# A change to a kernel

A Trainium2 kernel in raw Bass. Each change is traced through the code before it is run; then its result is given, and at the end why.

## The inputs

From the reference program:

~~~python
kernel_name = 'mk_decoder_postln_d2_seqx_r8_086ed8'
~~~

The reference program's inputs, by name, type and shape:

~~~text
x: float32 [32, 56, 128]
ctx_1024: float32 [32, 1500, 128]
L0_attn_wq: float32 [128, 128]
L0_attn_bq: float32 [128]
L0_attn_wk: float32 [128, 128]
L0_attn_bk: float32 [128]
L0_attn_wv: float32 [128, 128]
L0_attn_bv: float32 [128]
L0_attn_wo: float32 [128, 128]
L0_attn_bo: float32 [128]
L0_xattn_Wk: float32 [128, 128]
L0_xattn_Wv: float32 [128, 128]
L0_xattn_bv: float32 [128]
L0_xattn_Wq: float32 [128, 128]
L0_xattn_bq: float32 [128]
L0_xattn_Wo: float32 [128, 128]
L0_xattn_bo: float32 [128]
L0_ffn_w_up: float32 [8, 512, 128]
L0_ffn_w_down: float32 [8, 128, 512]
L0_ffn_b_up: float32 [8, 512]
L0_ffn_b_down: float32 [8, 128]
L0_ffn_w_router: float32 [8, 128]
L1_attn_ln_g: float32 [128]
L1_attn_ln_b: float32 [128]
L1_attn_mix_w: float32 [128, 1, 3]
L1_attn_mix_b: float32 [128]
L1_attn_Wi: float32 [128, 128]
L1_attn_bi: float32 [128]
L1_attn_Wsin: float32 [128, 32]
L1_attn_bsin: float32 [32]
L1_attn_Wd: float32 [128, 32]
L1_attn_bd: float32 [32]
L1_attn_Wsel: float32 [128, 32]
L1_attn_bsel: float32 [32]
L1_attn_Wso: float32 [32, 128]
L1_attn_bso: float32 [128]
L1_attn_Wg: float32 [128, 128]
L1_attn_bg: float32 [128]
L1_attn_Wout: float32 [128, 128]
L1_attn_bout: float32 [128]
L1_xattn_ln_gamma: float32 [128]
L1_xattn_ln_beta: float32 [128]
L1_xattn_w_q: float32 [128, 1024]
L1_xattn_w_kv: float32 [128, 2048]
L1_xattn_w_out: float32 [1024, 128]
L1_xattn_b_out: float32 [128]
L1_xattn_gate: float32 [1]
L1_ffn_shared_gate: float32 [256, 128]
L1_ffn_shared_up: float32 [256, 128]
L1_ffn_shared_down: float32 [128, 256]
L1_ffn_gate_w: float32 [8, 128, 256]
L1_ffn_up_w: float32 [8, 128, 256]
L1_ffn_down_w: float32 [8, 256, 128]
L1_ffn_router_w: float32 [8, 128]
L1_ffn_routing_bias: float32 [8]
~~~

## The kernel

This version passes the check below. Parts that the changes do not touch are left out, as marked.

~~~python
from contextlib import ExitStack
import numpy as np
import concourse.bass as bass
from concourse import mybir
fp32 = mybir.dt.float32
fp32r = mybir.dt.float32r
u32 = mybir.dt.uint32
fp16 = mybir.dt.float16
ALU = mybir.AluOpType
ACT = mybir.ActivationFunctionType
AX = mybir.AxisListType
B, S, D = 32, 56, 128
SP = 64
PAIRS = B // 2
CK = 4
CHUNKS = PAIRS // CK
CB = 2 * CK
CT = CB * S
C, KT, KP = 1500, 12, 125
CP = KT * 128
# ... lines 21 to 25 left out
def this(i, n=1, per=1):
    return i * per + (per + n)
def last(i, n=1, per=1):
    return i * per + n
class Core:
    def __init__(self, nc, ctx, dram):
        self.nc, self.ctx, self.dram = nc, ctx, dram
        self.used = []
    def sb(self, ctx, name, shape, dt=fp32):
        return ctx.enter_context(self.nc.sbuf_tensor(name, shape, dt))
# ... lines 36 to 49 left out
def setup_phase(k):
    nc, d = k.nc, k.dram
    with ExitStack() as ctx:
# ... lines 53 to 61 left out
        def _(sp):
            for name, dst in k.loads:
                sp.dma_start(dst, d[name]).then_inc(k.weights_loaded, 16)
            sp.dma_start(k.x_feat[:, :, :], d["xT"]).then_inc(x_loaded, 16)
            sp.wait_ge(pads_zeroed, 1)
            for h in range(2):
                sp.dma_start(k.x_tok[h * SP:h * SP + S, :, :], d["x_pairs"][h]).then_inc(x_loaded, 16)
            sp.wait_ge(x_loaded, 3 * 16)
# ... lines 70 to 72 left out
            def step(instruction):
                nonlocal n
                n += 1
                instruction.then_inc(consts_built, 1)
# ... lines 77 to 131 left out
def open_sems(engine, per, *sems):
    for s in sems:
        engine.sem_inc(s, per)
class Tail:
# ... lines 136 to 192 left out
    def vector_moments(self, dve, i, p):
# ... lines 194 to 197 left out
        dve.sem_inc(self.aggregating, 1)
# ... lines 199 to 207 left out
    def vector_normalise(self, dve, i, p):
        nc = self.k.nc
        dve.wait_ge(self.rstd_ready, this(i, p + 1, self.per))
        if self.final:
            nc.vector.tensor_scalar(self.k.x_tok[:, bass.ds(i * self.per + p, 1), :], self.r[:, p:p + 1, :],
# ... lines 213 to 220 left out
    def vector_inner_moments(self, dve, i, p):
# ... lines 222 to 225 left out
        dve.sem_inc(self.aggregating, 1)
# ... lines 227 to 241 left out
    def pool_store(self, pool, i, p):
        pool.wait_ge(self.xn_ready, this(i, p + 1, self.per))
        pool.sem_inc(self.storing, 1)
        pool.tensor_copy(self.k.x_tok[:, bass.ds(i * self.per + p, 1), :], self.xn[:, p:p + 1, :])\
# ... lines 246 to 249 left out
    def scalar_store(self, act, i, p, bank):
# ... lines 251 to 256 left out
        dst = k.x_feat[:, bass.ds(2 * (i * self.per + p), 2), :]
# ... lines 258 to 266 left out
    def vector_logits(self, dve, i, p, bank):
        dve.wait_ge(self.logits_ready, this(i, p + 1, self.per))
        self.k.nc.vector.tensor_copy(self.k.logits[:, bass.ds(i * self.per + p, 1), :],
                                     bank.unsqueeze(1)).then_inc(self.logits_kept, 1)
class PairSteps:
# ... lines 272 to 275 left out
    def count(self, i, s, lag):
        pairs = s - lag + 1
        if isinstance(i, int):
            pairs = max(min(pairs, PAIRS - i * self.PER), -i * self.PER)
        return this(i, pairs, self.PER)
    def pair(self, i, s, stage):
        d = s - self.lag[stage]
        if isinstance(i, int) and not 0 <= i * self.PER + d < PAIRS:
            return None
        return i + d // self.PER, d % self.PER
    def run(self, engine, step):
# ... lines 287 to 289 left out
        with engine.Fori(self.fill // PER, PAIRS // PER) as i:
            for s in range(PER):
                step(i, s)
        for s in range(PAIRS, PAIRS + max(self.lag.values())):
            step(s // PER, s % PER)
def self_attention_phase(k):
# ... lines 296 to 299 left out
    with ExitStack() as ctx:
# ... lines 301 to 327 left out
        def _(sp):
            for name, dst in k.late_loads:
                sp.dma_start(dst, k.dram[name]).then_inc(late_weights_loaded, 16)
            for p in range(2):
                sp.dma_start(k.ctxT[:, p, :, :], k.dram["ctxT"][2 * p:2 * p + 2, :, :].rearrange("b d c -> d b c"))\
                    .then_inc(k.ctxT_loaded[p], 16)
                sp.dma_start(k.ctxN[:, p, :, :], k.dram["ctxN"][2 * p:2 * p + 2, :, :, :].rearrange("b q t d -> q b (t d)"))\
                    .then_inc(k.ctxN_loaded[p], 16)
            sp.wait_ge(late_weights_loaded, 16 * len(k.late_loads))
        @block.gpsimd
        def _(pool):
            open_sems(pool, PER, xbo_ready, keys_ready)
            t.open_pool(pool)
            def step(i, s):
                at = pair(i, s, "norm")
                if at:
                    t.pool_store(pool, *at)
                at = pair(i, s, "project")
                if at:
                    j, p = at
                    pool.wait_ge(k_kept, this(j, p + 1, PER))
                    pool.wait_ge(scores_ready, last(j, p + 1, PER))
                    for half in range(2):
                        done = pool.tensor_tensor(kexp[:, p, half, :, :],
                                                  kf[:, p, half, :].unsqueeze(1).to_broadcast([128, H0, S]),
                                                  k.head_mask[:, :].unsqueeze(2).to_broadcast([128, H0, S]), ALU.mult)
                    done.then_inc(keys_ready, 1)
                at = pair(i, s, "attend")
                if at:
                    j, p = at
                    pool.wait_ge(t.r_ready, last(j, p + 1, PER))
                    pool.tensor_tensor(xbo[:, p:p + 1, :], k.x_tok[:, bass.ds(j * PER + p, 1), :],
                                       k.bo_row0[:, :].unsqueeze(1), ALU.add).then_inc(xbo_ready, 1)
                at = pair(i, s, "output")
                if at:
                    t.pool_rstd(pool, *at)
            steps.run(pool, step)
        @block.tensor
        def _(pe):
# ... lines 367 to 369 left out
            def step(i, s):
                at = pair(i, s, "project")
                if at:
                    j, p = at
                    x = k.x_feat[:, bass.ds(2 * (j * PER + p), 2), :]
# ... lines 375 to 435 left out
        def _(dve):
# ... lines 437 to 439 left out
            def step(i, s):
# ... lines 441 to 444 left out
                if at:
# ... lines 446 to 448 left out
                    nc.vector.tensor_tensor(sm[:, p, :, :].rearrange("p (a h) s -> p a h s", a=2),
                                            psum[:, 0:2, 0:8 * S].rearrange("p a (h s) -> p a h s", h=8),
                                            k.window_mask[:, :].unsqueeze(1).unsqueeze(1)
# ... lines 452 to 455 left out
                    nc.vector.tensor_tensor(sm[:, p, :, :], sm[:, p, :, :],
                                            mx[:, p, :].unsqueeze(2).to_broadcast([128, H0, S]),
                                            ALU.subtract).then_inc(shifted, 1)
                at = pair(i, s, "transpose")
                if at:
# ... lines 461 to 467 left out
                    nc.vector.tensor_tensor(vexp[:, p, :, :],
                                            psum[0:2 * S, 2, 0:2 * D].rearrange("p (b d) -> p b d", b=2),
                                            k.value_mask[0:2 * S, :, :, :].rearrange("p a c j -> p (a c j)")
                                            .unsqueeze(1).to_broadcast([2 * S, 2, D]), ALU.mult).then_inc(v_kept, 1)
# ... lines 472 to 480 left out
                if at:
# ... lines 482 to 485 left out
                    nc.vector.tensor_tensor(on[:, p, :].rearrange("p (h d) -> p h d", h=H0),
                                            psum[:, 6, 0:128].rearrange("p (h d) -> p h d", h=H0),
                                            rinv[:, p, :].unsqueeze(2).to_broadcast([128, H0, DH0]),
# ... lines 489 to 491 left out
        def _(act):
# ... lines 493 to 495 left out
            def step(i, s):
                at = pair(i, s, "project")
                if at:
                    j, p = at
                    act.wait_ge(kq_ready, this(j, p + 1, PER))
                    act.wait_ge(keys_ready, last(j, p + 1, PER))
                    nc.scalar.activation(kf[:, p, :, :], psum[:, 3, 0:2 * S].rearrange("p (b s) -> p b s", b=2),
                                         ACT.Identity, bias=k.bk0[:, :]).then_inc(k_kept, 1)
                    act.wait_ge(scores_ready, last(j, p + 1, PER))
                    nc.scalar.activation(qs[:, p, :, 0:S], psum[:, 3, 2 * S:4 * S].rearrange("p (b s) -> p b s", b=2),
                                         ACT.Identity, bias=k.bq0_scaled[:, :], scale=DH0 ** -0.5).then_inc(q_kept, 1)
                at = pair(i, s, "output")
                if at:
                    j, p = at
                    act.wait_ge(oT_ready, this(j, p + 1, PER))
                    act.wait_ge(y_ready, last(j, p + 1, PER))
                    nc.scalar.activation(oT[:, p, :], psum[:, 7, 0:128], ACT.Identity, bias=k.bv0[:, :])\
                        .then_inc(oT_kept, 1)
                at = pair(i, s, "scores")
                if at:
                    j, p = at
                    act.wait_ge(v_ready, last(j, p + 1, PER))
                    nc.scalar.activation(xdup[:, p, :, :, :], k.x_feat[:, bass.ds(2 * (j * PER + p), 2), :]
                                         .unsqueeze(2).to_broadcast([128, 2, 2, S]), ACT.Copy).then_inc(xdup_ready, 1)
                at = pair(i, s, "transpose")
                if at:
                    j, p = at
                    act.wait_ge(prT_ready, this(j, p + 1, PER))
                    act.wait_ge(o_ready, last(j, p + 1, PER))
                    nc.scalar.activation(prT[:, p, :, :].rearrange("p (a h) s -> p a (h s)", a=2),
                                         psum[0:2 * S, 4:6, :], ACT.Copy).then_inc(prT_kept, 1)
                at = pair(i, s, "norm")
                if at:
                    t.scalar_store(act, *at, psum[:, 7, 256:384])
                at = pair(i, s, "scores")
                if at:
                    j, p = at
                    act.wait_ge(shifted, this(j, p + 1, PER))
                    act.wait_ge(prT_ready, last(j, p + 1, PER))
                    act.wait_ge(sum_ready, last(j, p + 1, PER))
                    nc.scalar.activation(pr[:, p, :, :], sm[:, p, :, :], ACT.Exp).then_inc(exp_ready, 1)
            steps.run(act, step)
def context_attention_phase(k):
# ... lines 539 to 542 left out
    with ExitStack() as ctx:
# ... lines 544 to 547 left out
        ctxT, ctxN, ctxT_loaded, ctxN_loaded = k.ctxT, k.ctxN, k.ctxT_loaded, k.ctxN_loaded
# ... lines 549 to 557 left out
        tops = k.sb(ctx, "ca_tops", [128, PAIRS])
# ... lines 559 to 567 left out
        def _(sp):
            def load_T(i, p):
                sp.wait_ge(scores_ready, last(i, p + 1, PER))
                sp.wait_ge(top_ready, last(i, p + 1, PER))
                sp.dma_start(ctxT[:, p, :, :],
                             k.dram["ctxT"][bass.ds(4 * i + 2 * p, 2), :, :].rearrange("b d c -> d b c"))\
                    .then_inc(ctxT_loaded[p], 16)
            def load_N(i, p):
                sp.wait_ge(pv_ready, last(i, p + 1, PER))
                sp.dma_start(ctxN[:, p, :, :],
                             k.dram["ctxN"][bass.ds(4 * i + 2 * p, 2), :, :, :].rearrange("b q t d -> q b (t d)"))\
                    .then_inc(ctxN_loaded[p], 16)
            for p in range(PER):
                load_T(1, p)
            with sp.Fori(1, PAIRS // PER - 1) as i:
                for p in range(PER):
                    load_T(i + 1, p)
                    load_N(i, p)
            for p in range(PER):
                load_N(PAIRS // PER - 1, p)
        @block.gpsimd
        def _(pool):
            open_sems(pool, PER, xb_ready)
            t.open_pool(pool)
            def step(i, s):
                at = pair(i, s, "norm")
                if at:
                    t.pool_store(pool, *at)
                at = pair(i, s, "values")
                if at:
                    j, p = at
                    pool.wait_ge(t.r_ready, last(j, p + 1, PER))
                    pool.tensor_tensor(xb[:, p:p + 1, :], k.x_tok[:, bass.ds(j * PER + p, 1), :],
                                       k.cross_row[:, :].unsqueeze(1), ALU.add).then_inc(xb_ready, 1)
                at = pair(i, s, "output")
                if at:
                    t.pool_rstd(pool, *at)
            steps.run(pool, step)
        @block.tensor
        def _(pe):
# ... lines 608 to 622 left out
            def step(i, s):
                at = pair(i, s, "project")
                if at:
# ... lines 626 to 629 left out
                    nc.tensor.matmul(psum[:, 7, 0:2 * S], k.wqT0x[:, :], k.x_feat[:, bass.ds(2 * (j * PER + p), 2), :],
                                     start=True, stop=True).then_inc(qp_ready, 1)
                at = pair(i, s, "scores")
                if at:
                    j, p = at
                    pe.wait_ge(qk_kept, this(j, p + 1, PER))
                    pe.wait_ge(ctxT_loaded[p], (j + 1) * 16)
                    pe.wait_ge(exp_ready, this(j, p, PER))
                    for half in range(2):
                        for c in range(4):
                            done = nc.tensor.matmul(psum[half * SP:(half + 1) * SP, c, 0:Q4], qk[:, p, half, :],
                                                    ctxT[:, p, half, c * Q4:(c + 1) * Q4], start=True, stop=True)
# ... lines 642 to 703 left out
        def _(dve):
# ... lines 705 to 708 left out
            def step(i, s):
# ... lines 710 to 756 left out
                if at:
                    j, p = at
                    dve.wait_ge(ctxT_loaded[p], (j + 1) * 16)
                    nc.vector.tensor_reduce(tops[:, bass.ds(j * PER + p, 1)], ctxT[:, p, :, :], AX.XY, ALU.max,
                                            apply_absolute_value=True).then_inc(top_ready, 1)
            steps.run(dve, step)
            dve.wait_ge(top_ready, last(PAIRS // PER, PER, PER))
# ... lines 764 to 770 left out
            def step(i, s):
                at = pair(i, s, "output")
                if at:
                    j, p = at
                    act.wait_ge(oT_ready, this(j, p + 1, PER))
                    act.wait_ge(y_ready, last(j, p + 1, PER))
                    nc.scalar.activation(oT[:, p, :], psum[:, 7, 0:128], ACT.Copy).then_inc(oT_kept, 1)
                at = pair(i, s, "transpose")
                if at:
                    j, p = at
                    act.wait_ge(prT_ready, this(j, 3 * p + 2, 3 * PER))
                    act.wait_ge(pv_ready, last(j, p + 1, PER))
                    nc.scalar.activation(prT[:, p, 4:8, :].rearrange("p a b -> p (a b)"), psum[0:KP, 5, :],
                                         ACT.Copy).then_inc(odd_kept, 1)
                at = pair(i, s, "norm")
                if at:
                    t.scalar_store(act, *at, psum[:, 7, 256:384])
                at = pair(i, s, "scores")
                if at:
                    j, p = at
                    act.wait_ge(max_ready, this(j, p + 1, PER))
                    act.wait_ge(prT_ready, last(j, 3 * p + 3, 3 * PER))
                    act.wait_ge(rinv_ready, last(j, p + 1, PER))
                    nc.scalar.activation(pr[:, p, :].rearrange("p (a c) -> p a c", a=4), psum[:, 0:4, 0:Q4],
                                         ACT.Exp, bias=negmax[:, p, :], accum_out=rs[:, p, :]).then_inc(exp_ready, 1)
                at = pair(i, s, "project")
                if at:
                    j, p = at
                    act.wait_ge(qk_ready, this(j, p + 1, PER))
                    act.wait_ge(scores_ready, last(j, p + 1, PER))
                    nc.scalar.activation(qk[:, p, :, 0:S], psum[:, 7, 0:2 * S].rearrange("p (b s) -> p b s", b=2),
                                         ACT.Copy).then_inc(qk_kept, 1)
                at = pair(i, s, "values")
                if at:
                    j, p = at
                    act.wait_ge(pv_ready, this(j, p + 1, PER))
                    act.wait_ge(oT_ready, last(j, p + 1, PER))
                    nc.scalar.activation(o_tok[:, p, :], psum[:, 6, 0:128], ACT.Copy).then_inc(o_kept, 1)
            steps.run(act, step)
def routing_phase(k, layer):
    nc = k.nc
    with ExitStack() as ctx:
        sem = lambda name: k.sem(ctx, f"route{layer}_{name}")
        sb = lambda name, shape, dt=fp32: k.sb(ctx, f"route{layer}_{name}", shape, dt)
        best = sb("best", [128, PAIRS, 8])
        index_u = sb("index_u", [128, PAIRS, 8], u32)
        index = sb("index", [128, PAIRS, 2])
        gap, e2, total, inv, w2 = (sb(x, [128, PAIRS, 1]) for x in ("gap", "e2", "total", "inv", "w2"))
        hot = sb("hot", [128, PAIRS, E])
        first = sb("first", [128, PAIRS, E])
        biased = sb("biased", [128, PAIRS, E])
# ... lines 822 to 840 left out
        def _(sp):
            if layer == 0:
                for x, (name, dst) in enumerate(fold_loads):
                    sp.dma_start(dst[:, :, :], k.dram[name]).then_inc(fold_loaded[x // 2], 16)
                return
            for name, loads in k.expert_loads.items():
                for array, dst in loads:
                    sp.dma_start(dst, k.dram[array]).then_inc(loaded[name], 16)
        wide = lambda v: v.to_broadcast([128, PAIRS, E])
        experts = k.expert_index[:, :].unsqueeze(1).to_broadcast([128, PAIRS, E])
# ... lines 851 to 864 left out
        def _(dve):
            n = 0
            def step(instruction):
                nonlocal n
                n += 1
                instruction.then_inc(step_done, 1)
                dve.wait_ge(step_done, n)
            values = k.logits
            if layer == 1:
                nc.vector.tensor_tensor(biased[:, :, :], k.logits[:, :, :],
                                        k.router_bias_row1[:, :].unsqueeze(1).to_broadcast([128, PAIRS, E]),
# ... lines 876 to 878 left out
            for g in range(PAIRS):
                last_max = nc.vector.max(best[:, g, :], values[:, g, :])
            step(last_max)
            for g in range(PAIRS):
# ... lines 883 to 940 left out
def expert_phase(k, layer):
# ... lines 942 to 945 left out
    with ExitStack() as ctx:
# ... lines 947 to 970 left out
        def run(engine, chunk, tail):
            chunk(0, lambda e, at: None, first=True)
            with engine.Fori(1, CHUNKS - 1) as i:
                chunk(i, lambda e, at: tail(i - 1, e, at))
            chunk(CHUNKS - 1, lambda e, at: tail(CHUNKS - 2, e, at), end=True)
# ... lines 976 to 988 left out
        def _(pool):
# ... lines 990 to 994 left out
            def chunk(i, tail, first=False, end=False):
                pool.wait_ge(spread_ready, last(i, E, E))
                pool.tensor_copy(wc[:, :, :], k.expert_weights[:, bass.ds(i * CK, CK), :]).then_inc(wc_ready, 1)
# ... lines 998 to 1023 left out
        def _(sp):
            if not final:
                return
            with sp.Fori(0, CHUNKS) as i:
                sp.wait_ge(t.xn_ready, n(i, CK - 1))
                for h in range(2):
                    sp.dma_start(k.out[bass.ds(i * CB, CB), :, :].rearrange("(g h) s d -> h s g d", h=2)[h],
                                 k.x_tok[h * SP:h * SP + S, bass.ds(i * CK, CK), :]).then_inc(out_stored, 16)
            sp.wait_ge(out_stored, CHUNKS * 2 * 16)
        @block.tensor
        def _(pe):
# ... lines 1035 to 1044 left out
            def chunk(i, tail, first=False, end=False):
# ... lines 1046 to 1115 left out
        def _(dve):
# ... lines 1117 to 1123 left out
            def x_low(i):
                dve.wait_ge(x_hi_ready, this(i))
                nc.vector.tensor_tensor(x_lo[:, :].rearrange("p (b s) -> p b s", b=CB), k.x_feat[:, bass.ds(i * CB, CB), :],
# ... lines 1127 to 1136 left out
            def chunk(i, tail, first=False, end=False):
# ... lines 1138 to 1197 left out
                if not end:
                    x_low(i + 1)
                weigh(NE - 1)
            def tail(i, e, at, after=False):
                p = e - 1
                if at == 1 and 0 <= p < CK:
                    dve.wait_ge(y_ready, n(i, p))
                    nc.vector.tensor_tensor(t.r[:, p:p + 1, :], psum[:, 6 + e % 2, 0:128].unsqueeze(1),
                                            k.x_tok[:, bass.ds(i * CK + p, 1), :], ALU.add).then_inc(t.r_ready, 1)
# ... lines 1207 to 1219 left out
        def _(act):
# ... lines 1221 to 1225 left out
            def x_high(i):
                act.wait_ge(up_ready, last(i, NT, NT) if layer == 0 else last(i, 2 * NT, 2 * NT))
                nc.scalar.activation(x_hi[:, :].rearrange("p (b s) -> p b s", b=CB), k.x_feat[:, bass.ds(i * CB, CB), :],
                                     ACT.Copy).then_inc(x_hi_ready, 1)
            x_high(0)
            def chunk(i, tail, first=False, end=False):
# ... lines 1232 to 1237 left out
                for e in range(NE):
# ... lines 1239 to 1259 left out
                    if e == NE - 1 and not end:
# ... lines 1261 to 1273 left out
def state_space_phase(k):
    nc = k.nc
    N1 = 32
    with ExitStack() as ctx:
# ... lines 1278 to 1305 left out
        def run(engine, chunk, tail):
            chunk(0, None)
            with engine.Fori(1, CHUNKS) as i:
# ... lines 1309 to 1311 left out
        def _(pool):
# ... lines 1313 to 1316 left out
            def tail(i):
                for c in range(2):
                    _, mean_var, var_eps, rstd, _ = norms[c]
                    pool.wait_ge(mean_var_ready[c], this(i, CK, CK))
                    pool.tensor_tensor(var_eps[:, :, :], mean_var[:, :, 1:2],
                                       k.eps[:, :].unsqueeze(1).to_broadcast([128, CK, 1]), ALU.add).then_inc(var_eps_ready[c], 1)
                    pool.wait_ge(var_eps_ready[c], this(i))
                    pool.wait_ge(xn_ready[c], last(i, CK, CK))
                    pool.tensor_tensor(rstd[:, :, :], var_eps[:, :, :],
                                       k.minus_half[:, :].unsqueeze(1).to_broadcast([128, CK, 1]), ALU.pow)\
                        .then_inc(rstd_ready[c], 1)
                pool.wait_ge(xn_ready[0], this(i, CK, CK))
                pool.sem_inc(storing, 1)
                pool.tensor_copy(k.x_tok[:, bass.ds(i * CK, CK), :], norms[0][4][:, :, :]).then_inc(tok_stored, 1)
            def chunk(i, previous):
                pool.wait_ge(step_done, last(i, MIXED, NV))
                pool.tensor_copy(hp[:, :, 1:S + 1], k.x_feat[:, bass.ds(i * CB, CB), :]).then_inc(h_ready, 1)
                if previous is not None:
                    tail(previous)
                x = k.x_tok[:, bass.ds(i * CK, CK), :]
                pool.tensor_tensor(xb[:, :, :], x, k.bout_row1[:, :].unsqueeze(1).to_broadcast([128, CK, D]), ALU.add)\
                    .then_inc(xb_ready, 1)
                pool.wait_ge(xb_ready, this(i))
                pool.sem_inc(storing, 1)
# ... lines 1341 to 1376 left out
        def _(dve):
# ... lines 1378 to 1381 left out
            def measure(i, c, source):
# ... lines 1383 to 1385 left out
                for p in range(CK):
                    dve.wait_ge(moments_ready[c], this(i, p + 1, CK))
                    dve.sem_inc(aggregating, 1)
# ... lines 1389 to 1449 left out
        def _(act):
            open_sems(act, 5, act_ready)
            open_sems(act, 1, feat_stored)
            def tail(i):
                act.wait_ge(xT_ready, this(i))
                nc.scalar.activation(k.x_feat[:, bass.ds(i * CB, CB), :],
# ... lines 1456 to 1465 left out
def cross_attention_phase(k):
    nc = k.nc
    W = C // 3
    UQ = 128 // H1
    UPS = S // UQ
    NU = 2 * UPS
    GA = 4
    GROUP_UNITS = [[h * UPS + u for u in g] for h in range(2) for g in (range(GA), range(GA, UPS))]
    NG = len(GROUP_UNITS)
    VALUES = {s: (g, s - UPS - GROUP_UNITS[g][0]) for g in range(NG) for s in (u + UPS for u in GROUP_UNITS[g])}
    EVACUATE = {max(GROUP_UNITS[g]) + UPS: g for g in range(NG)}
    H_SLOT = [s % 3 for s in range(NU)]
    P_SLOT = [GA * (s // UPS) + s % UPS if s % UPS < GA else 2 * GA + s % UPS - GA for s in range(NU)]
    HB = 4
    NB = H1 // HB
    PROJECT, OUTPUT, RESIDUAL, NORMALISE, STORE, LOGITS = {3: 0, 4: 1, 5: 2, 6: 3}, {7: 0, 8: 1}, 9, 10, 11, 12
    SCALE = DH1 ** -0.5
    P_ONE, N_ONE, TINY = 16384.0, 8192.0, 1.0e-25
    PIECES = [(j * W, (j + 1) * W) for j in range(3)]
    with ExitStack() as ctx:
        t = Tail(k, ctx, "xa", router=k.router1, per=1)
        sem = lambda name: k.sem(ctx, "xa_" + name)
        sb = lambda name, shape, dt=fp32: k.sb(ctx, "xa_" + name, shape, dt)
        q_full = sb("q_full", [128, 2, S, H1])
        q_hi, q_lo = sb("q_hi", [128, 2, S, H1], fp32r), sb("q_lo", [128, 2, S, H1], fp32r)
        ctxT, ctxP = sb("ctxT", [128, C]), sb("ctxP", [128, CP])
        c_hi, c_lo = sb("c_hi", [128, 2, C], fp32r), sb("c_lo", [128, 2, C], fp32r)
        n_hi, n_lo = sb("n_hi", [128, 2, CP], fp16), sb("n_lo", [128, 2, CP], fp16)
        h = sb("h", [128, 3, 2, CP], fp16)
        prT = sb("prT", [128, 2 * GA + UPS - GA, 2 * KT, 128], fp16)
        negmax, rs, rinv = sb("negmax", [128, 2, 1]), sb("rs", [128, 2, 1]), sb("rinv", [128, 2, 1])
        total = sb("total", [128, 2, 1])
        ctx_top, n_unit, n_scale, unscale = (sb(x, [128, 1]) for x in ("ctx_top", "n_unit", "n_scale", "unscale"))
        on = sb("on", [128, H1, 2, SP])
        ybo = sb("ybo", [128, D])
        psum = ctx.enter_context(nc.psum_tensor("xa_psum", [128, 8, 512], fp32))
        ctxT_loaded, ctxP_loaded = sem("ctxT_loaded"), sem("ctxP_loaded")
        top_spread, top_ready, unit_ready, scale_ready = sem("top_spread"), sem("top_ready"), sem("unit_ready"), sem("scale_ready")
        q_ready, q_kept, q_hi_ready, q_lo_ready = sem("q_ready"), sem("q_kept"), sem("q_hi_ready"), sem("q_lo_ready")
        c_hi_ready, c_lo_ready, splitting = sem("c_hi_ready"), sem("c_lo_ready"), sem("splitting")
        issuing = sem("issuing")
        n_scaled, n_hi_ready, n_lo_ready = sem("n_scaled"), sem("n_hi_ready"), sem("n_lo_ready")
        scores_ready, max_ready, exp_ready = sem("scores_ready"), sem("max_ready"), sem("exp_ready")
        total_ready, rinv_ready = sem("total_ready"), sem("rinv_ready")
        h1_ready, h2_ready = sem("h1_ready"), sem("h2_ready")
        transposed = [sem(f"transposed{s}") for s in range(NU)]
        pv_ready, on_kept = sem("pv_ready"), sem("on_kept")
        on_zeroed, y_ready, ybo_ready = sem("on_zeroed"), sem("y_ready"), sem("ybo_ready")
        block = ctx.enter_context(nc.Block())
        def unit(i, s):
            return (i, s) if s >= 0 else (i - 1, s + NU)
        def q_count(i, c):
            return this(i, c + 1, NB)
        def group_at(i, s):
            if s in VALUES:
                return (i, *VALUES[s])
            return (i - 1, *VALUES[s + NU])
        def evacuation_at(i, s):
            if s in EVACUATE:
                return i, EVACUATE[s]
            if s + NU in EVACUATE:
                return i - 1, EVACUATE[s + NU]
            return None
        def run(engine, step, prologue, epilogue):
            prologue()
            for s in range(NU):
                step(0, s, first=True)
            with engine.Fori(1, PAIRS - 1) as i:
                for s in range(NU):
                    step(i, s)
            for s in range(NU):
                step(PAIRS - 1, s, end=True)
# ... lines 1538 to 1555 stand in the diff
                b, u = s // UPS, s % UPS
                if u < GA:
                    sp.wait_ge(pv_ready, last(i, 2 * b + 1, NG))
                else:
                    sp.wait_ge(pv_ready, this(i, 2 * b, NG))
# ... lines 1561 to 1584 stand in the diff
            t.open_pool(pool)
            pool.memset(on[:, :, :, :], 0.0).then_inc(on_zeroed, 1)
            def split_q(i, b):
                pool.wait_ge(q_kept, q_count(i, NB - 1))
                pool.wait_ge(scores_ready, last(i, (b + 1) * UPS, NU))
                pool.sem_inc(splitting, 1)
                pool.tensor_copy(q_hi[:, b, :, :], q_full[:, b, :, :]).then_inc(q_hi_ready, 1)
                pool.wait_ge(q_hi_ready, this(i, b + 1, 2))
                pool.tensor_tensor(q_lo[:, b, :, :], q_full[:, b, :, :], q_hi[:, b, :, :].bitcast(fp32), ALU.subtract)\
                    .then_inc(q_lo_ready, 1)
            def split_c(i, b):
                pool.wait_ge(ctxT_loaded, i * 32 + 16 * (b + 1))
                pool.wait_ge(scores_ready, last(i, (b + 1) * UPS, NU))
                pool.sem_inc(splitting, 1)
                pool.tensor_copy(c_hi[:, b, :], ctxT[:, :]).then_inc(c_hi_ready, 1)
                pool.wait_ge(c_hi_ready, this(i, b + 1, 2))
                pool.tensor_tensor(c_lo[:, b, :], ctxT[:, :], c_hi[:, b, :].bitcast(fp32), ALU.subtract)\
                    .then_inc(c_lo_ready, 1)
            def split_n(i, b):
                pool.wait_ge(ctxP_loaded, i * 32 + 16 * (b + 1))
                pool.sem_inc(splitting, 1)
                pool.tensor_scalar(ctxP[:, :], ctxP[:, :], n_scale[:, :], None, ALU.mult).then_inc(n_scaled, 1)
                pool.wait_ge(pv_ready, last(i, 2 * b + 2, NG))
                pool.wait_ge(n_scaled, this(i, b + 1, 2))
                pool.sem_inc(splitting, 1)
                pool.tensor_copy(n_hi[:, b, :], ctxP[:, :]).then_inc(n_hi_ready, 1)
                pool.wait_ge(n_hi_ready, this(i, b + 1, 2))
                pool.tensor_tensor(n_lo[:, b, :], ctxP[:, :], n_hi[:, b, :], ALU.subtract).then_inc(n_lo_ready, 1)
            def windows(i, first=False, end=False):
                split_q(i, 1)
                split_c(i, 1)
                if first:
                    pool.wait_ge(scale_ready, 3)
                split_n(i, 0)
                if not end:
                    split_q(i + 1, 0)
                    split_c(i + 1, 0)
                if not first:
                    t.pool_rstd(pool, i - 1, 0)
                split_n(i, 1)
                if not first:
                    t.pool_store(pool, i - 1, 0)
            split_q(0, 0)
            split_c(0, 0)
            windows(0, first=True)
            with pool.Fori(1, PAIRS - 1) as i:
                windows(i)
            windows(PAIRS - 1, end=True)
            t.pool_rstd(pool, PAIRS - 1, 0)
            t.pool_store(pool, PAIRS - 1, 0)
        @block.tensor
        def _(pe):
            open_sems(pe, NB, q_ready)
            open_sems(pe, NU, scores_ready)
            open_sems(pe, NG, pv_ready)
            open_sems(pe, 1, y_ready)
            t.open_tensor(pe)
            def project(i, c):
                for j in range(HB):
                    done = nc.tensor.matmul(psum[:, 7, j * 2 * S:(j + 1) * 2 * S], k.key_query[:, c * HB + j, :],
                                            k.x_feat[:, bass.ds(2 * i, 2), :], start=True, stop=True)
                done.then_inc(q_ready, 1)
            def scores(i, s):
                b, p0, bank = s // UPS, (s % UPS) * UQ, 3 * (s % 2)
                if s % UPS == 0:
                    pe.wait_ge(q_lo_ready, this(i, b + 1, 2))
                    pe.wait_ge(c_lo_ready, this(i, b + 1, 2))
                qh = q_hi[:, b, p0:p0 + UQ, :].rearrange("p a b -> p (a b)")
                ql = q_lo[:, b, p0:p0 + UQ, :].rearrange("p a b -> p (a b)")
                for j, (a, z) in enumerate(PIECES):
                    pe.wait_ge(h2_ready, this(i, 3 * (s - 2) + j + 1, 3 * NU))
# ... lines 1656 to 1660 left out
            def values(i, g, part):
                units, b = GROUP_UNITS[g], g // 2
                m = len(units)
                if part == 0:
                    pe.wait_ge(n_lo_ready, this(i, b + 1, 2))
# ... lines 1666 to 1686 left out
            def step(i, s, first=False, end=False):
                scores(i, s)
                if s >= UPS or not first:
                    values(*group_at(i, s))
                if s in PROJECT and not end:
                    c = PROJECT[s]
                    if not first:
                        pe.wait_ge(t.logits_kept, last(i - 1))
                    pe.wait_ge(q_kept, q_count(i + 1, c - 1))
                    project(i + 1, c)
                if s in OUTPUT and not first:
                    if not end:
                        pe.wait_ge(q_kept, q_count(i + 1, NB - 1))
                    outputs(i - 1, OUTPUT[s])
                if s == STORE and not first:
                    pe.wait_ge(ybo_ready, this(i - 1))
                    t.tensor_transpose(pe, i - 1, 0, psum[:, 7, 128:256])
                if s == LOGITS and not first:
                    pe.wait_ge(t.feat_stored, this(i - 1))
                    t.tensor_logits(pe, i - 1, 0, psum[:, 7, 0:E])
# ... lines 1707 to 1714 left out
            def epilogue():
                i = PAIRS - 1
# ... lines 1717 to 1726 left out
        def _(dve):
            open_sems(dve, NU, max_ready, total_ready, rinv_ready)
            open_sems(dve, 3 * NU, h2_ready)
# ... lines 1730 to 1732 left out
            def maximum(i, s):
                bank = 3 * (s % 2)
                dve.wait_ge(scores_ready, this(i, s + 1, NU))
                nc.vector.tensor_reduce(negmax[:, s % 2, :], psum[:, bank:bank + 3, 0:W], AX.XY, ALU.max, negate=True)\
                    .then_inc(max_ready, 1)
            def inverse(i, s):
                dve.wait_ge(exp_ready, this(i, s + 1, NU))
                nc.vector.tensor_scalar(total[:, s % 2, :], rs[:, s % 2, :], 1.0 / P_ONE, None, ALU.mult).then_inc(total_ready, 1)
                dve.wait_ge(total_ready, this(i, s + 1, NU))
                nc.vector.reciprocal(rinv[:, s % 2, :], total[:, s % 2, :]).then_inc(rinv_ready, 1)
            def low_part(i, s):
                bank = 3 * (s % 2)
                dve.wait_ge(rinv_ready, this(i, s + 1, NU))
                for j, (a, z) in enumerate(PIECES):
                    if j != 1:
                        dve.wait_ge(h1_ready, this(i, 2 * s + (1 if j == 0 else 2), 2 * NU))
# ... lines 1749 to 1759 left out
            def residual(i):
# ... lines 1761 to 1763 left out
                nc.vector.scalar_tensor_tensor(t.r[:, :, :], ybo[:, :].unsqueeze(1), k.gate_tanh[:, :],
                                               k.x_tok[:, bass.ds(i, 1), :], ALU.mult, ALU.add).then_inc(t.r_ready, 1)
                t.vector_moments(dve, i, 0)
            def step(i, s, first=False, end=False):
                if s or not first:
                    inverse(*unit(i, s - 1))
                maximum(i, s)
                if s or not first:
                    low_part(*unit(i, s - 1))
                if s >= UPS or not first:
                    at = evacuation_at(i, s)
                    if at:
                        evacuate(*at)
                if not first:
                    if s == RESIDUAL:
                        residual(i - 1)
                    if s == NORMALISE:
                        t.vector_normalise(dve, i - 1, 0)
                    if s == LOGITS:
                        t.vector_logits(dve, i - 1, 0, psum[:, 7, 0:E])
            def prologue():
                dve.memset(h[:, :, :, C:CP].rearrange("p a b c -> p (a b) c"), 0.0)
                dve.wait_ge(top_spread, 1)
                nc.vector.tensor_reduce(ctx_top[:, :], psum[:, 7, 0:128], AX.X, ALU.max).then_inc(top_ready, 1)
                dve.wait_ge(top_ready, 1)
                nc.vector.tensor_scalar(n_unit[:, :], ctx_top[:, :], TINY, 1.0 / N_ONE, ALU.max, ALU.mult).then_inc(unit_ready, 1)
                dve.wait_ge(unit_ready, 1)
                nc.vector.reciprocal(n_scale[:, :], n_unit[:, :]).then_inc(scale_ready, 1)
                nc.vector.tensor_scalar(unscale[:, :], n_unit[:, :], 1.0 / P_ONE, None, ALU.mult).then_inc(scale_ready, 1)
                dve.wait_ge(on_zeroed, 1)
                dve.wait_ge(scale_ready, 2)
                dve.sem_inc(scale_ready, 1)
            def epilogue():
                i = PAIRS - 1
                inverse(i, NU - 1)
                low_part(i, NU - 1)
                for s in range(UPS):
                    at = evacuation_at(i + 1, s)
                    if at:
                        evacuate(*at)
                residual(i)
                t.vector_normalise(dve, i, 0)
                t.vector_logits(dve, i, 0, psum[:, 7, 0:E])
            run(dve, step, prologue, epilogue)
        @block.scalar
        def _(act):
            open_sems(act, NB, q_kept)
            open_sems(act, NU, exp_ready)
            open_sems(act, 2 * NU, h1_ready)
            t.open_scalar(act)
            def keep_q(i, c):
                if c == 0:
                    act.wait_ge(q_lo_ready, last(i, 2, 2))
                act.wait_ge(q_ready, q_count(i, c))
                for b in range(2):
                    done = nc.scalar.activation(
                        q_full[:, b, :, c * HB:(c + 1) * HB].rearrange("p s h -> p h s"),
                        psum[:, 7, 0:HB * 2 * S].rearrange("p (h b s) -> p h b s", h=HB, b=2)[:, :, b, :],
                        ACT.Copy, scale=SCALE)
                done.then_inc(q_kept, 1)
            def exponentials(i, s):
                bank = 3 * (s % 2)
                act.wait_ge(max_ready, this(i, s + 1, NU))
                nc.scalar.activation(psum[:, bank:bank + 3, 0:W], psum[:, bank:bank + 3, 0:W], ACT.Exp,
                                     bias=negmax[:, s % 2, :], accum_out=rs[:, s % 2, :]).then_inc(exp_ready, 1)
            def high_part(i, s, first):
                bank = 3 * (s % 2)
                if s >= 3:
                    act.wait_ge(transposed[s - 3], (i + 1) * 16)
                elif not first:
                    act.wait_ge(transposed[max(x for x in range(NU) if H_SLOT[x] == s)], i * 16)
                act.wait_ge(rinv_ready, this(i, s + 1, NU))
                for a, z in ((0, 2), (2, 3)):
# ... lines 1837 to 1842 stand in the diff
                    keep_q(i + 1, PROJECT[s])
# ... lines 1844 to 1850 stand in the diff
                t.scalar_store(act, PAIRS - 1, 0, psum[:, 7, 128:256])
            run(act, step, prologue, epilogue)
def declare_attention0(k, ctx):
    sb = lambda name, shape, dt=fp32: k.sb(ctx, name, shape, dt)
    k.window_mask = sb("window_mask", [128, S])
    k.head_mask = sb("head_mask", [128, H0])
    k.value_mask = sb("value_mask", [128, H0 // 2, 2, DH0])
    k.wqT0, k.wkT0, k.wvT0, k.woT0 = (sb(n, [128, D]) for n in ("wqT0", "wkT0", "wvT0", "woT0"))
    k.bq0, k.bk0, k.bv0 = (sb(n, [128, 1]) for n in ("bq0", "bk0", "bv0"))
    k.bq0_scaled = sb("bq0_scaled", [128, 1])
    k.bo_row0 = sb("bo_row0", [128, D])
    k.wqT0x, k.wk0x, k.wv0x, k.woT0x, k.value_out0 = (sb(n, [128, D]) for n in ("wqT0x", "wk0x", "wv0x", "woT0x", "value_out0"))
    k.bq0x, k.bv0x = (sb(n, [128, 1]) for n in ("bq0x", "bv0x"))
    k.bo_row0x = sb("bo_row0x", [128, D])
    k.cross_row = sb("cross_row", [128, D])
def declare(k, ctx):
    sb = lambda name, shape, dt=fp32: k.sb(ctx, name, shape, dt)
    k.x_tok = sb("x_tok", [128, PAIRS, D])
    k.x_feat = sb("x_feat", [128, B, S])
    k.ident = sb("ident", [128, 128])
    k.minus_half = sb("minus_half", [128, 1])
    k.eps = sb("eps", [128, 1])
    k.expert_index_u = sb("expert_index_u", [128, E], u32)
    k.expert_index = sb("expert_index", [128, E])
    k.router0 = sb("router0", [128, E])
    k.ln_g1, k.ln_b1, k.mix_b1, k.bi1, k.bg1, k.bso1 = (sb(n, [128, 1]) for n in ("ln_g1", "ln_b1", "mix_b1", "bi1", "bg1", "bso1"))
    k.mix_w1 = sb("mix_w1", [128, 3])
    k.wi1, k.wg1, k.wout1 = (sb(n, [128, D]) for n in ("wi1", "wg1", "wout1"))
    k.wsin1, k.wd1, k.wsel1 = (sb(n, [128, 32]) for n in ("wsin1", "wd1", "wsel1"))
    k.wso1 = sb("wso1", [32, D])
    k.bsin1, k.bd1, k.bsel1 = (sb(n, [32, 1]) for n in ("bsin1", "bd1", "bsel1"))
    k.bout_row1 = sb("bout_row1", [128, D])
    k.gamma1, k.beta1 = (sb(n, [128, 1]) for n in ("gamma1", "beta1"))
    k.key_query = sb("key_query", [128, H1, D])
    k.value_out = sb("value_out", [128, H1, D])
    k.bout_row1x = sb("bout_row1x", [128, D])
    k.gate_in, k.gate_tanh = sb("gate_in", [128, 1]), sb("gate_tanh", [128, 1])
    k.router1 = sb("router1", [128, E])
    k.router_bias_row1 = sb("router_bias_row1", [128, E])
    k.logits = sb("logits", [128, PAIRS, E])
    k.expert_weights = sb("expert_weights", [128, PAIRS, E])
    k.ctx_max = sb("ctx_max", [128, 1])
def declare_loads(k, ctx):
    sem = lambda name: k.sem(ctx, name)
    k.weights_loaded = sem("weights_loaded")
    k.loads = [
        ("L0_wqT", k.wqT0[:, :]), ("L0_wkT", k.wkT0[:, :]), ("L0_wvT", k.wvT0[:, :]), ("L0_woT", k.woT0[:, :]),
        ("L0_bq", k.bq0[:, :]), ("L0_bk", k.bk0[:, :]), ("L0_bv", k.bv0[:, :]), ("L0_bo", k.bo_row0[:, :]),
        ("X0_wqT", k.wqT0x[:, :]), ("X0_wk", k.wk0x[:, :]), ("X0_wv", k.wv0x[:, :]), ("X0_woT", k.woT0x[:, :]),
        ("X0_bq", k.bq0x[:, :]), ("X0_bv", k.bv0x[:, :]), ("X0_bo", k.bo_row0x[:, :]), ("gate", k.gate_in[:, :]),
    ]
    k.late_loads = [
        ("F0_router", k.router0[:, :]),
        ("L1_ln_g", k.ln_g1[:, :]), ("L1_ln_b", k.ln_b1[:, :]), ("L1_mix_b", k.mix_b1[:, :]),
        ("L1_bi", k.bi1[:, :]), ("L1_bg", k.bg1[:, :]), ("L1_bso", k.bso1[:, :]), ("L1_mix_w", k.mix_w1[:, :]),
        ("L1_wi", k.wi1[:, :]), ("L1_wg", k.wg1[:, :]), ("L1_wout", k.wout1[:, :]),
        ("L1_wsin", k.wsin1[:, :]), ("L1_wd", k.wd1[:, :]), ("L1_wsel", k.wsel1[:, :]), ("L1_wso", k.wso1[:, :]),
        ("L1_bsin", k.bsin1[:, :]), ("L1_bd", k.bd1[:, :]), ("L1_bsel", k.bsel1[:, :]), ("L1_bout", k.bout_row1[:, :]),
        ("L1_gamma", k.gamma1[:, :]), ("L1_beta", k.beta1[:, :]), ("X1_bout", k.bout_row1x[:, :]),
        ("F1_router", k.router1[:, :]), ("F1_router_bias", k.router_bias_row1[:, :]),
    ]
def declare_weights0(k, ctx):
    sb = lambda name, shape: k.sb(ctx, name, shape)
    k.up0 = sb("up0", [128, E, U0])
    k.up_bias0 = sb("up_bias0", [128, E, U0 // 128])
    k.down0 = sb("down0", [128, E, U0 // 128, D])
    k.down_bias0 = sb("down_bias0", [128, E])
    k.late_loads += [("F0_up", k.up0[:, :, :]), ("F0_up_bias", k.up_bias0[:, :, :]),
                     ("F0_down", k.down0[:, :, :, :]), ("F0_down_bias", k.down_bias0[:, :])]
def declare_context_ring(k, ctx):
    k.ctxT = k.sb(ctx, "ctxT", [128, 2, 2, C])
    k.ctxN = k.sb(ctx, "ctxN", [KP, 2, 2, KT * D])
    k.ctxT_loaded = [ctx.enter_context(k.nc.semaphore(f"ctxT_loaded{p}")) for p in range(2)]
    k.ctxN_loaded = [ctx.enter_context(k.nc.semaphore(f"ctxN_loaded{p}")) for p in range(2)]
    k.context_semaphores = [s.num for s in k.ctxT_loaded + k.ctxN_loaded]
# ... lines 1926 to 1941 left out
def layouts(a):
# ... lines 1943 to 1948 left out
    out = {
        "x_pairs": c(a["x"].reshape(PAIRS, 2, S, D).transpose(1, 2, 0, 3)),
        "xT": c(a["x"].transpose(2, 0, 1)),
        "ctxT": c(ctx.transpose(0, 2, 1)),
        "ctxP": c(np.pad(ctx, ((0, 0), (0, CP - C), (0, 0))).reshape(B, KT, 128, D).transpose(0, 2, 1, 3)),
# ... lines 1954 to 1981 left out
def build(nc, dram, out):
    with ExitStack() as ctx:
        k = Core(nc, ctx, dram)
# ... lines 1985 to 2005 left out
def kernel(**inputs):
# ... lines 2007 to 2010 left out
    dram = {}
    for name, a in arrays.items():
        ap = nc.dram_tensor(name, list(a.shape), fp32, kind="ExternalInput").ap()
        name = name[3:]
        dram[name] = ap.partition_broadcast(128) if name in ROWS else ap
    out = nc.dram_tensor("out_0", [B, S, D], fp32, kind="ExternalOutput").ap()
    build(nc, dram, out)
    r = run_bass_kernel_spmd(nc, [arrays], core_ids=[0])
    return r.results[0]["out_0"]
~~~

## The check

Each version is built for the chip and then run in the instruction-level simulator with its race detector on. The run must end, and the outputs must be finite and agree with the reference within bounds. A version can fail by a data race, a semaphore race, a deadlock, NaN or inf, wrong values, a read of memory that it has not written, or a refusal by the build. The simulator fills memory that was never written with NaN and refuses most reads of bytes that still belong to an earlier tile.

## Change 1, to the kernel above

~~~diff
--- before.py
+++ after.py
@@ -1538,18 +1538,6 @@
             epilogue()
         @block.sync
         def _(sp):
-            def load_T(i, h_):
-                sp.wait_ge(c_lo_ready, this(i, h_, 2))
-                sp.sem_inc(issuing, 1)
-                sp.dma_start(ctxT[:, :].unsqueeze(1),
-                             k.dram["ctxT"][bass.ds(2 * i + h_, 1), :, :].rearrange("b d c -> d b c"))\
-                    .then_inc(ctxT_loaded, 16)
-            def load_P(i, h_):
-                sp.wait_ge(n_lo_ready, this(i, h_, 2))
-                sp.sem_inc(issuing, 1)
-                sp.dma_start(ctxP[:, :].unsqueeze(1),
-                             k.dram["ctxP"][bass.ds(2 * i + h_, 1), :, :, :].rearrange("b q t d -> q b (t d)"))\
-                    .then_inc(ctxP_loaded, 16)
             def transpose(i, s):
                 sp.wait_ge(h2_ready, this(i, 3 * s + 3, 3 * NU))
                 sp.sem_inc(issuing, 1)
@@ -1561,24 +1549,9 @@
                 sp.sem_inc(issuing, 1)
                 sp.dma_start_transpose(prT[:, P_SLOT[s], :, :], h[:, H_SLOT[s], :, :].rearrange("p a c -> p (a c)"))\
                     .then_inc(transposed[s], 16)
-            def step(i, s, end=False):
-                transpose(i, s)
-                if s == 1 and not end:
-                    load_T(i + 1, 0)
-                if s == 4:
-                    load_P(i, 1)
-                if s == 8 and not end:
-                    load_T(i + 1, 1)
-                if s == 11 and not end:
-                    load_P(i + 1, 0)
-            load_T(0, 0)
-            load_P(0, 0)
-            load_T(0, 1)
-            with sp.Fori(0, PAIRS - 1) as i:
+            with sp.Fori(0, PAIRS) as i:
                 for s in range(NU):
-                    step(i, s)
-            for s in range(NU):
-                step(PAIRS - 1, s, end=True)
+                    transpose(i, s)
         @block.gpsimd
         def _(pool):
             open_sems(pool, 2, c_hi_ready, c_lo_ready, n_scaled, n_hi_ready, n_lo_ready, q_hi_ready, q_lo_ready)
@@ -1837,6 +1810,16 @@
                     nc.scalar.activation(h[:, H_SLOT[s], 0, a * W:z * W].rearrange("p (a c) -> p a c", c=W),
                                          psum[:, bank + a:bank + z, 0:W], ACT.Identity, scale=rinv[:, s % 2, :])\
                         .then_inc(h1_ready, 1)
+            def load_T(i, b):
+                act.wait_ge(c_lo_ready, this(i, b, 2))
+                act.dma_start(ctxT[:, :].unsqueeze(1),
+                              k.dram["ctxT"][bass.ds(2 * i + b, 1), :, :].rearrange("b d c -> d b c"))\
+                    .then_inc(ctxT_loaded, 16)
+            def load_P(i, b):
+                act.wait_ge(n_lo_ready, this(i, b, 2))
+                act.dma_start(ctxP[:, :].unsqueeze(1),
+                              k.dram["ctxP"][bass.ds(2 * i + b, 1), :, :, :].rearrange("b q t d -> q b (t d)"))\
+                    .then_inc(ctxP_loaded, 16)
             def step(i, s, first=False, end=False):
                 exponentials(i, s)
                 if s in PROJECT and not end:
@@ -1844,7 +1827,18 @@
                 if s == STORE and not first:
                     t.scalar_store(act, i - 1, 0, psum[:, 7, 128:256])
                 high_part(i, s, first)
+                if s == 2 and not end:
+                    load_T(i + 1, 0)
+                if s == 5:
+                    load_P(i, 1)
+                if s == 9 and not end:
+                    load_T(i + 1, 1)
+                if s == 13 and not end:
+                    load_P(i + 1, 0)
             def prologue():
+                load_T(0, 0)
+                load_P(0, 0)
+                load_T(0, 1)
                 for c in range(NB):
                     keep_q(0, c)
             def epilogue():
~~~

### Trace

1. The diff, hunk by hunk.
   - Hunk 1, `@block.sync`: `load_T` and `load_P` are removed, with their waits on `c_lo_ready` and `n_lo_ready`, their `sp.sem_inc(issuing, 1)`, and the DMAs into `ctxT` and `ctxP`.
   - Hunk 2, `@block.sync`: `step`, the three opening loads and the peeled last trip go. `sp.Fori(0, PAIRS)` now holds only `transpose(i, s)`.
   - Hunk 3, `@block.scalar`: `load_T` and `load_P` appear on `act`, with the same waits, slices and completion semaphores, without `issuing`.
   - Hunk 4, ACT `step`: loads after `high_part` at s = 2, 5, 9 and 13. ACT `prologue`: `load_T(0, 0)`, `load_P(0, 0)`, `load_T(0, 1)` ahead of the `keep_q` loop.

2. Sizes. `PROJECT` has entries 0 to 3 and `NB = H1 // HB` with `HB = 4`. The line giving `H1` is left out, but `PROJECT` fits NB = 4, so H1 = 16, UQ = 8, UPS = 7, NU = 14 and NG = 4. Then s = 13 is the last step of a pair, so every new hook is reached. `this(i, n, per)` is i*per + per + n. `last` is lower by per. The `open_sems` calls supply the first per counts.

3. Operands of the moved DMAs. They are plain copies from DRAM to SBUF, fp32 to fp32. The Trainium skill's page on DMA says a DMA issued from ACT is HWDGE just as one issued from SP, and plain copies suit it. `b` is 0 or 1, so the DRAM index 2*i + b runs from 0 to 31, inside B = 32. The shapes are the old ones. Legality closes here.

4. Transposes. All of them still come from SP, so there is still only one transposing stream. The loads next to them are ordinary DMAs, which the DMA page allows beside a transpose. For the loop, `transpose(i, s)` takes i from 0 to 15 with the same s order as before, so the merged last trip has the same counts. No fault arises.

5. Steady state on ACT, middle trip i = 5. An in-order queue now blocks on pool work, so each hook is tested for a cycle.
   - s = 2, `load_T(6, 0)`: `c_lo_ready` >= 6*2 + 2 + 0 = 14, that is 2 opening counts and 12 splits, so `split_c(5, 1)` must be done. Pool reaches it at the start of `windows(5)`. It needs the scores of pair 4 and `ctxT_loaded` >= 192, whose load was issued at s = 9 of pair 4. Nothing later on ACT is needed.
   - s = 5, `load_P(5, 1)`: `n_lo_ready` >= 5*2 + 2 + 1 = 13, so `split_n(5, 0)`. Its `ctxP` load was issued at s = 13 of pair 4, and its `pv_ready` wait asks for group 1 of pair 4. This one closes.
   - s = 9, `load_T(6, 1)`: `c_lo_ready` >= 15, so `split_c(6, 0)`. Before it stands `split_q(6, 0)`, which needs the four `keep_q(6, c)`. ACT issues those at s = 3 to 6, earlier than s = 9. This one closes too.
   - s = 13, `load_P(6, 0)`: `n_lo_ready` >= 14, so `split_n(5, 1)`, after `pool_rstd` for pair 4, which follows the residual of DVE step 9. ACT is past that by s = 13.
   The steady hooks show no cycle in the printed lines.

6. Last trip. For i = 15, `end=True` suppresses the loads at s = 2, 9 and 13. `load_P(15, 1)` at s = 5 remains. That gives 32 loads of each tensor, matching the pool's largest waits of 15*32 + 32 = 512. Counts agree.

7. Prologue, first load. `load_T(0, 0)` waits `c_lo_ready` >= this(0, 0, 2) = 2. Pool supplies 2 in its opening line `open_sems(pool, 2, c_hi_ready, c_lo_ready, n_scaled, n_hi_ready, n_lo_ready, q_hi_ready, q_lo_ready)`. `load_P(0, 0)` likewise waits `n_lo_ready` >= 2, met by the same line. Both go out.

8. Prologue, third load. `load_T(0, 1)` waits `c_lo_ready` >= this(0, 1, 2) = 0 + 2 + 1 = 3. The opening gives 2, so one real increment is required. Its printed producer is the last line of `split_c`, and the first call is `split_c(0, 0)`. Can pool reach it while ACT stands at this wait?
   Pool's order is `split_q(0, 0)`, then `split_c(0, 0)`. The first line of `split_q` is `pool.wait_ge(q_kept, q_count(i, NB - 1))`, which is this(0, 4, 4) = 8.
   `q_kept` receives 4 from `open_sems(act, NB, q_kept)`. The other 4 come from `done.then_inc(q_kept, 1)` in `keep_q`. For pair 0, ACT calls that only in `for c in range(NB): keep_q(0, c)`, which now stands after `load_T(0, 1)` in the same `prologue`.

9. The cycle with values. ACT waits for `c_lo_ready` 3 and the value is 2. Pool waits for `q_kept` 8 and the value is 4. PE may project one chunk, but nothing evacuates it. If NB were not 4, pool would still wait for 2*NB against an opening of NB.
   Could the ACT queue run `keep_q` past the blocked wait? The PSUM page says ScalarE queues are strict FIFO, and the wait stands in ACT's own instruction stream ahead of the activations, so it cannot. In the old version this wait stood on SP, where blocking did not hold back `keep_q`.

10. Other places. Dropping `issuing` takes away a separate instruction between wait and DMA. The overwrite of `ctxT` is still behind a wait on `c_lo_ready`, and pool issues its subtract after the copy to `c_hi` has completed, so no unordered read shows. Any report from the race detector on the printed lines would need the DMA of `load_T(0, 1)` to issue, and it never does.

11. Weighing. The steady hooks close, and step 8's cycle is certain on every schedule, at the start of this phase. Forecast: ACT and pool wait on each other for ever in the prologue, so the run does not end.

Verdict before the run: it deadlocks (chance of passing: 2 in 100).

### Result

The version deadlocked.

~~~text
DeadlockException: Deadlock detected!
simulate(): machine quiescent with 44 timeline(s) still parked — deadlock:
  core 0 I-6600: parked on SemWait { wait: SyncWait { sync_type: semaphore, id: 121, ant_name: Some("xa_h2_ready"), wait_mode: sem_ge_reg, wait_value: None, wait_reg: Some("SP_tmp_6597") }, receive_overhead_ns: 0 }
  core 0 I-6722: parked on SemWait { wait: SyncWait { sync_type: semaphore, id: 137, ant_name: Some("xa_q_kept"), wait_mode: sem_ge_imm, wait_value: Some(8), wait_reg: None }, receive_overhead_ns: 8 }
  core 0 I-6943: parked on SemWait { wait: SyncWait { sync_type: semaphore, id: 137, ant_name: Some("xa_q_kept"), wait_mode: sem_ge_imm, wait_value: Some(5), wait_reg: None }, receive_overhead_ns: 29 }
[cut]
~~~

## Trying a fix

Steps 8 and 9 found this. The `xa_q_kept` wait for 8 is the pool's in `split_q(0, 0)`; the wait for 5 is likely PE's between chunks. `xa_h2_ready` is SP's transpose downstream. The message is cut before any ACT line.

~~~diff
--- before.py
+++ after.py
@@ -1839,7 +1839,7 @@
                 load_T(0, 0)
                 load_P(0, 0)
-                load_T(0, 1)
                 for c in range(NB):
                     keep_q(0, c)
+                load_T(0, 1)
             def epilogue():
                 t.scalar_store(act, PAIRS - 1, 0, psum[:, 7, 128:256])
~~~

ACT now keeps all four chunks of pair 0 before it waits for `c_lo_ready` 3, so `q_kept` reaches 8 and `split_c(0, 0)` can finish. The load still precedes `step(0, 0)`, and pool needs it only in `split_c(0, 1)`. Load order and counts stay the same. The remaining risk is a later hook in ACT's queue that depends on a left-out wait, or a race report that the deadlock hid; the printed waits show neither. Chance of passing: 87 in 100.

The patched version passed the check.

The run confirms that this one move ends the hang and that the counts and later hooks hold in the simulator; the patched version was not run on a chip. It cures the fault and adds no order beyond need: `split_c(0, 0)` already needed all four `keep_q` calls, so the wait of `load_T(0, 1)` could never be met before them. Every load stays on ACT. The forecast for the patch rested in part on left-out lines, which the run included but the text cannot show. No second place needs mending.

## Why change 1 failed

The deciding rule is that a stream does not pass its own blocked wait; for ScalarE the Trainium skill's PSUM page supports it with its strict FIFO. Before the change the wait of `load_T(0, 1)` stood on SP, where it held back only SP's own DMAs and transposes, so `keep_q` on ACT could run. A chip would hang too; not run.

The trace in hindsight. The forecast was right. Steps 8 and 9 decided it, and the result bears out NB = 4. Step 10 holds: "it never does" speaks of the DMA of `load_T(0, 1)` alone, and the two loads before it, which do issue as step 7 says, overwrite nothing that this phase has read. Step 2 took H1 = 16 from `PROJECT`, as the line giving H1 is left out. The pass of the patched version settles, for the simulator, the steady-state doubts of step 5 and the doubt over `issuing` in the moved loads.

To carry over. When a wait moves from one engine's stream to another's, check in the prologue, the loop and the last trip whether the awaited increment depends, directly or through other engines, on work that now stands later in the same stream.
